# A change to a kernel

A Trainium2 kernel in Tile for eight cores. Each change is traced through the code before it is run; then its result is given, and at the end why.

## The inputs

From the reference program:

~~~python
kernel_name = 'mk_vit_tower_d1_tok_img1024_r4_2910c6'
~~~

The reference program's inputs, by name, type and shape, before any split over the cores:

~~~text
x: bfloat16 [32, 512, 256, 4]
L0_tok_weight: bfloat16 [256, 4]
L0_tok_weighted_sum: bfloat16 [256, 256]
L0_attn_Wq: bfloat16 [256, 256]
L0_attn_bq: bfloat16 [256]
L0_attn_Wk: bfloat16 [256, 256]
L0_attn_bk: bfloat16 [256]
L0_attn_Wv: bfloat16 [256, 256]
L0_attn_bv: bfloat16 [256]
L0_attn_Wo: bfloat16 [256, 256]
L0_attn_bo: bfloat16 [256]
L0_attn_Wpk: bfloat16 [256, 256]
L0_attn_bpk: bfloat16 [256]
L0_attn_Wpq: bfloat16 [256, 256]
L0_attn_bpq: bfloat16 [256]
L0_attn_rel_emb: bfloat16 [128, 256]
L0_attn_ln_g: bfloat16 [256]
L0_attn_ln_b: bfloat16 [256]
L0_ffn_router_w: bfloat16 [256, 8]
L0_ffn_router_b: bfloat16 [8]
L0_ffn_w1: bfloat16 [8, 256, 1024]
L0_ffn_b1: bfloat16 [8, 1024]
L0_ffn_w2: bfloat16 [8, 1024, 256]
L0_ffn_b2: bfloat16 [8, 256]
~~~

## The kernel

This version passes the check below. Parts that the changes do not touch are left out, as marked.

~~~python
import math
import numpy as np
import ml_dtypes
import concourse.bass as bass
from concourse.kernels.custom_comms import mesh
from concourse import mybir
F32 = mybir.dt.float32
BF = mybir.dt.bfloat16
U32 = mybir.dt.uint32
ALU = mybir.AluOpType
ACTF = mybir.ActivationFunctionType
AX = mybir.AxisListType
NPBF = ml_dtypes.bfloat16
GROUP = [list(range(8))]
def input_shard_spec():
    return {
        "x": (("core_a", "core_b", "hbm"), None, None, None),
        "L0_ffn_w1": (("core_a", "core_b", "hbm"), None, None),
        "L0_ffn_b1": (("core_a", "core_b", "hbm"), None),
        "L0_ffn_w2": (("core_a", "core_b", "hbm"), None, None),
        "L0_ffn_b2": (("core_a", "core_b", "hbm"), None),
    }
def _bucket(r):
    a = abs(r)
    if a <= 32:
        b = r
    else:
        b = (math.ceil(math.log(a / 32) / math.log(127 / 32) * 31 - 1e-5) + 32) * (1 if r > 0 else -1)
    return min(127, max(0, b + 64))
# ... lines 30 to 54 left out
def rstd(nc, t):
    nc.scalar.activation(out=t[:], in_=t[:], func=ACTF.Ln)
    nc.scalar.activation(out=t[:], in_=t[:], func=ACTF.Exp, scale=-0.5)
class K:
    pass
def load_consts(tc, k, pool, sp):
    nc = tc.nc
    cs = _consts()
    ident = cs.pop("ident")
    early = {n: cs.pop(n) for n in ("gx", "gy", "e2")}
    for group, where in (({"ident": ident}, pool), (early, sp), (cs, pool)):
        w = sum(v.shape[1] for v in group.values())
        t = where.tile([128, w], BF, name="c_" + next(iter(group)))
# ... lines 68 to 75 left out
    k.idf = pool.tile([128, 128], F32, name="c_idf")
    nc.gpsimd.tensor_copy(k.idf[:], k.ident)
def load_weights(tc, k, ins, pool):
    nc = tc.nc
    for n in ("Wq", "Wk", "Wv", "Wo", "Wpk", "Wpq"):
        t = pool.tile([128, 2, 256], BF, name="w_" + n)
        nc.gpsimd.dma_start(out=t[:], in_=ins["L0_attn_" + n][:, :].rearrange("(a p) f -> p a f", p=128))
        setattr(k, n, t)
def setup_tables(tc, k, ins, keep, sp):
    nc = tc.nc
    V = nc.vector
    if True:
        pp = k.pp
        rel = sp.tile([128, 256], BF, name="rel")
        nc.scalar.dma_start(out=rel[:], in_=ins["L0_attn_rel_emb"][:, :])
        bc = {}
        for n in ("ln_g", "ln_b", "bpk", "bpq"):
            t = sp.tile([128, 256], BF, name="bc_" + n)
            nc.scalar.dma_start(out=t[:], in_=ins["L0_attn_" + n][:].partition_broadcast(128))
            bc[n] = t
        st = sp.tile([128, 6], F32, name="st")
        mv = sp.tile([128, 2], F32, name="mv")
        V.bn_stats(out=st[:], in_=rel[:])
        V.bn_aggr(out=mv[:], in_=st[:])
        rs = sp.tile([128, 1], F32, name="rs")
        V.tensor_scalar(out=rs[:], in0=mv[:, 1:2], scalar1=1e-5, scalar2=None, op0=ALU.add)
        rstd(nc, rs)
        re0 = sp.tile([128, 256], F32, name="re0")
        V.tensor_scalar(out=re0[:], in0=rel[:], scalar1=mv[:, 0:1], scalar2=rs[:], op0=ALU.subtract, op1=ALU.mult)
        V.tensor_tensor(out=re0[:], in0=re0[:], in1=bc["ln_g"][:], op=ALU.mult)
        re = sp.tile([128, 256], BF, name="re")
# ... lines 107 to 110 left out
        pt = pp.tile([128, 4, 256], BF, name="pt", tag="sm")
        for a in range(2):
            nc.tensor.transpose(pt[:, 0, a * 128:(a + 1) * 128], re[:, a * 128:(a + 1) * 128], k.ident)
        reT = sp.tile([128, 256], BF, name="reT")
        V.tensor_copy(reT[:], pt[:, 0, :])
        P = {}
        for n in ("pk", "pq"):
            yield
            ps = pp.tile([128, 256], F32, name="ps_" + n, tag="sm")
            W = k.Wpk if n == "pk" else k.Wpq
            for a in range(2):
                nc.tensor.matmul(ps[:], reT[:, a * 128:(a + 1) * 128], W[:, a, :], start=(a == 0), stop=(a == 1))
            t = sp.tile([128, 256], BF, name="t_" + n)
            V.tensor_tensor(out=t[:], in0=ps[:], in1=bc["b" + n][:], op=ALU.add)
            P[n] = t
        k.tabX = nc.dram_tensor("tabX", [256, 512], BF)
        k.tabY = nc.dram_tensor("tabY", [16, 32, 512], BF)
        zr = sp.tile([128, 16, 136], BF, name="zr")
# ... lines 129 to 132 left out
        k.pds = [[nc.dram_tensor(f"pd{i}_{t}", [4, 128, 512], BF) for t in range(4)] for i in range(3)]
        dpk = sp.tile([128, 2], F32, name="dpk")
        for n, g, dram in (("pk", k.gx, k.tabX), ("pq", k.gy, k.tabY)):
            for a in range(2):
                yield
                yield
                ps = pp.tile([128, 512], F32, name="ps_tab", tag="sm")
                nc.tensor.matmul(ps[:], P[n][:, a * 128:(a + 1) * 128], g[:], start=True, stop=True)
                t = sp.tile([128, 512], BF, name="t_tab", bufs=2)
# ... lines 142 to 148 left out
        cols = sp.tile([128, 2, 3, 8], BF, name="cols")
        yield
        ps2 = pp.tile([128, 2, 2], F32, name="ps2", tag="sm")
        for a in range(2):
            nc.tensor.matmul(ps2[:, a, :], P["pq"][:, a * 128:(a + 1) * 128], k.e2, start=True, stop=True)
        pq2 = sp.tile([128, 2, 2], F32, name="pq2")
# ... lines 155 to 159 left out
        k.WqE = keep.tile([128, 2, 16, 32], BF, name="WqE")
        k.WkE = keep.tile([128, 2, 16, 32], BF, name="WkE")
# ... lines 162 to 164 left out
        for W, E, lo, hi in ((k.Wq, k.WqE, 0, 1), (k.Wk, k.WkE, 1, 3)):
# ... lines 166 to 168 left out
            wT = sp.tile([128, 2, 256], BF, name="wT" + nm)
            yield
            pt = pp.tile([128, 4, 256], BF, name="pt", tag="sm")
# ... lines 172 to 176 left out
            pe = pp.tile([128, 2, 16, 3], F32, name="pe", tag="sm")
# ... lines 178 to 184 left out
        bcol = sp.tile([128, 2, 2], BF, name="bcol")
# ... lines 186 to 188 left out
        pd = pp.tile([1, 3, 16, 4], F32, name="pd", tag="sm")
# ... lines 190 to 198 left out
        brow = sp.tile([128, 16, 4, 32], F32, name="brow")
        nc.scalar.dma_start(out=brow[0:96:32].rearrange("v h r d -> v (h r d)"), in_=bc0[:, :])
        brb = sp.tile([1, 2, 256], BF, name="brb")
# ... lines 202 to 209 left out
        bd = nc.dram_tensor("bext_rows", [48, 128], F32)
        nc.sync.dma_start(out=bd[:, :].rearrange("(v a) b -> v (a b)", v=3), in_=brow[0:96:32].rearrange("v h r d -> v (h r d)"))
        k.bext = keep.tile([128, 48], F32, name="bext")
        brt = sp.tile([48, 128], F32, name="brt")
# ... lines 214 to 218 left out
        pb = pp.tile([128, 48], F32, name="pb", tag="sm")
        nc.tensor.transpose(pb[:], brt[:], k.idf[0:48, 0:48])
        V.tensor_copy(k.bext[:], pb[:])
        k.rowm = keep.tile([128, 2], F32, name="rowm")
# ... lines 223 to 225 left out
        k.ksc = keep.tile([128, 2], F32, name="ksc")
# ... lines 227 to 231 left out
        k.WoP = keep.tile([128, 8, 256], BF, name="WoP")
        for b in range(4):
            nc.sync.dma_start(out=k.WoP[32 * b:32 * b + 32, :, :], in_=ins["L0_attn_Wo"][:, :].rearrange("(i r) o -> r i o", r=32))
        bvb = sp.tile([128, 2, 2], BF, name="bvb")
# ... lines 236 to 238 left out
        po = pp.tile([128, 2], F32, name="po", tag="sm")
# ... lines 240 to 242 left out
        k.bo2 = keep.tile([128, 2], F32, name="bo2")
# ... lines 244 to 247 left out
def put_values(nc, k, t, pv):
    src = pv[:].rearrange("p u (i o d) -> p u i o d", o=2, d=16)
    dst = k.Va[:, t:t + 2, :, :].rearrange("p u (i o) r -> p u i o r", o=2)
    for o in range(2):
        nc.scalar.copy(dst[:, :, :, o, 16 * o:16 * o + 16], src[:, :, :, o, :])
def tok_stage(tc, k, ins, sp, side):
    nc = tc.nc
    V = nc.vector
    T = nc.tensor
    pp = k.pp
    wd = sp.tile([128, 2, 4], F32, name="wd")
    V.tensor_copy(wd[:], k.wdb[:])
    wsT = sp.tile([128, 2, 256], BF, name="wsT")
# ... lines 261 to 263 left out
    def trans(c, n):
        if n == 0:
            xts[c] = sp.tile([128, 2, 4, 512], BF, name="xT", bufs=2)
        i, d = n // 4, n % 4
        if d % 2 == 0:
            pxs[c] = pp.tile([128, 1024], BF, name="px", bufs=2)
# ... lines 270 to 279 left out
    def mix(c, u):
        a, d = u // 4, u % 4
        cs = slice(c * 512, (c + 1) * 512)
        ph = pp.tile([128, 512], F32, name="ph", bufs=3)
        for i in range(2):
            T.matmul(ph[:], wsT[:, i, a * 128:(a + 1) * 128], xts[c][:, i, d, :], start=(i == 0), stop=(i == 1))
        if d == 0:
            nc.scalar.activation(out=k.hT[:, a, cs], in_=ph[:], func=ACTF.Copy, scale=wd[:, a, 0:1])
        else:
            V.scalar_tensor_tensor(out=k.hT[:, a, cs], in0=ph[:], scalar=wd[:, a, d:d + 1], in1=k.hT[:, a, cs], op0=ALU.mult, op1=ALU.add)
    def norm(c):
        cs = slice(c * 512, (c + 1) * 512)
        hb = sp.tile([128, 2, 512], BF, name="hb", bufs=2)
        sq = sp.tile([128, 2, 512], BF, name="sq", bufs=2)
        pm = pp.tile([128, 512], F32, name="pm")
        p2 = pp.tile([128, 512], F32, name="p2", tag="p2")
# ... lines 296 to 301 left out
        ms = sp.tile([128, 512], F32, name="ms", bufs=2)
        m2 = sp.tile([128, 512], F32, name="m2", bufs=2)
# ... lines 304 to 307 left out
        for a in range(2):
            xc = sp.tile([128, 512], F32, name="xc", bufs=2)
            nc.gpsimd.tensor_tensor(out=xc[:], in0=k.hT[:, a, cs], in1=ms[:], op=ALU.subtract)
            V.tensor_tensor(out=k.xh[:, a, cs], in0=xc[:], in1=m2[:], op=ALU.mult)
    def values(c, t):
        pv = pp.tile([128, 2, 256], F32, name="pv", tag="p2")
        for u in range(2):
            for a in range(2):
                o = c * 512 + (t + u) * 128
                T.matmul(pv[:, u, :], k.xh[:, a, o:o + 128], k.Wv[:, a, :], start=(a == 0), stop=(a == 1), skip_group_check=True)
        put_values(nc, k, c * 4 + t, pv)
    with tc.manual_schedule(engines={mybir.EngineType.PE}):
        pw = pp.tile([128, 1024], BF, name="px", bufs=2)
# ... lines 321 to 326 left out
        for c in range(4):
            for u in range(8):
                mix(c, u)
                if c < 3:
                    trans(c + 1, u)
                if c > 0 and u == 2:
                    norm(c - 1)
                if c > 1 and u < 2:
                    values(c - 2, 2 * u)
                next(side, None)
# ... lines 337 to 339 left out
def attention(tc, k, mode="plain", flag=None):
    nc = tc.nc
    V = nc.vector
    T = nc.tensor
# ... lines 344 to 346 left out
    with tc.sbuf_pool(name="atts", bufs=1) as sp, tc.psum_pool(name="attp", bufs=1) as pp:
        ALL = (0, 4)
        def project(W, h, bs, tag="prep"):
            p = pp.tile([128, 512], F32, name="prep", tag=tag)
            for a in range(2):
                for b in range(*bs):
                    T.matmul(p[32 * b:32 * b + 32, :], W[:, a, h, :], k.xh[:, a, b * 512:(b + 1) * 512], start=(a == 0), stop=(a == 1), skip_group_check=True)
            return p
        def prep_q(h, st, bs=ALL):
            pq = project(k.WqE, h, bs, "prep" if bs == ALL else "cx")
            if bs[0] == 0:
                st.qs = k.qs0 if h == 0 else sp.tile([128, 512], BF, name="qs", bufs=4)
# ... lines 359 to 368 left out
        def spread_q(h, st, bs):
            if bs[0] == 0:
                st.rep = sp.tile([128, 4, 512], BF, name="rep", bufs=2)
                st.Qd = sp.tile([128, 4, 512], BF, name="dgq", bufs=3)
            rep = st.rep
            n = bs[1] - bs[0]
            a0 = qd[h][:, :, :]
            nc.sync.dma_start(out=rep[:, bs[0]:bs[1], :].rearrange("p b t -> p (b t)"), in_=bass.AP(tensor=a0.tensor, offset=512 * bs[0], ap=[[0, 8], [2048, 16], [1, 512 * n]]))
            m = k.rmask
            mb = bass.AP(tensor=m.tensor, offset=m.offset, ap=[list(m.ap[0]), [0, 64], [1, 8]])
            for b in range(*bs):
                eng = V if h == 0 and b > 0 else nc.gpsimd
                eng.tensor_tensor(out=st.Qd[:, b, :].rearrange("p (g r) -> p g r", r=8), in0=rep[:, b, :].rearrange("p (g r) -> p g r", r=8), in1=mb, op=ALU.mult)
        def prep_k(h, st, bs=ALL):
            pk = project(k.WkE, h, bs)
            if bs[0] == 0:
                st.KR = k.KR0 if h == 0 else sp.tile([128, 512], BF, name="KR", bufs=4)
                st.KL = k.KL0 if h == 0 else sp.tile([128, 256], BF, name="KL", bufs=4)
                st.Y = sp.tile([128, 4, 4, 384], BF, name="Y", bufs=3)
            r = slice(32 * bs[0], 32 * bs[1])
            V.tensor_scalar(out=st.KR[r, :], in0=pk[r, :], scalar1=k.ksc[r, 0:1], scalar2=k.bext[r, 16 + h:17 + h], op0=ALU.mult, op1=ALU.add)
            if bs != ALL:
                nc.scalar.activation(out=st.KL[r, :], in_=pk[r, 256:512], func=ACTF.Identity, scale=k.ksc[r, 1:2], bias=k.bext[r, 32 + h:33 + h])
                return
            V.tensor_scalar(out=st.KL[r, :], in0=pk[r, 256:512], scalar1=k.ksc[r, 1:2], scalar2=k.bext[r, 32 + h:33 + h], op0=ALU.mult, op1=ALU.add)
        def tables(h):
            st = K()
            st.h = h
            st.TY = k.TY0 if h == 0 else sp.tile([128, 377], BF, name="TY", bufs=3)
            a0 = k.tabY[:, :, :]
            nc.sync.dma_start(out=st.TY[:], in_=bass.AP(tensor=a0.tensor, offset=h * 32 * 512, ap=[[0, 4], [512, 32], [1, 377]]))
            st.WX = k.WX0 if h == 0 else sp.tile([128, 504], BF, name="WX", bufs=3)
            a0 = k.tabX[:, :]
            nc.sync.dma_start(out=st.WX[:], in_=bass.AP(tensor=a0.tensor, offset=h * 16 * 512, ap=[[1, 8], [512, 16], [1, 504]]))
            return st
        def pmat(st, kt, b, out):
            T.matmul(out, st.KR[32 * b:32 * b + 32, kt * 128:(kt + 1) * 128], st.TY[32 * b:32 * b + 32, :], start=True, stop=True)
        def bank(i):
            return pp.tile([128, 4, 128], F32, name=f"ps{i}")[:].rearrange("p a b -> p (a b)")[:, 0:377]
        def pfast(st, bs):
            for kt in range(4):
                y = (k.ht, k.tl)[kt // 2][:].rearrange("p j b d -> p (j b d)")[:, 1508 * (kt % 2):1508 * (kt % 2) + 1508].rearrange("p (b v) -> p b v", b=4)
                tiles = [bank(b) for b in range(*bs) if kt % 2 == 0 or b not in (1, 2)]
                if kt % 2:
                    py = pp.tile([128, 2, 512], F32, name="py")
                    tiles[1:1] = [py[:, 0, 0:377], py[:, 1, 0:377]]
                for b in range(*bs):
                    pmat(st, kt, b, tiles[b])
                nc.scalar.copy(y[:, 0, :], tiles[0])
                if kt % 2:
                    V.tensor_copy(y[:, 1:3, :], py[:, :, 0:377])
                else:
                    V.tensor_copy(y[:, 1, :], tiles[1])
                    (nc.scalar.copy if bs != ALL else V.tensor_copy)(y[:, 2, :], tiles[2])
                if bs == ALL:
                    nc.scalar.copy(y[:, 3, :], tiles[3])
                pstore(st, kt, y, bs, False)
        def plast(st):
            y = sp.tile([128, 4, 377], BF, name="ysb", bufs=3)
            for kt in range(4):
                t = bank(kt)
                pmat(st, kt, 3, t)
                if kt % 2:
                    V.tensor_copy(y[:, kt, :], t)
                else:
                    nc.scalar.copy(y[:, kt, :], t)
                pstore(st, kt, y[:, kt:kt + 1, :], (3, 4), False)
        def pstage(st, kt, bp):
            if bp == 0:
                st.ysb = sp.tile([128, 4, 377], BF, name="ysb", bufs=3)
            py = pp.tile([128, 2, 512], F32, name="py")
            for i in range(2):
                b = 2 * bp + i
                T.matmul(py[:, i, 0:377], st.KR[32 * b:32 * b + 32, kt * 128:(kt + 1) * 128], st.TY[32 * b:32 * b + 32, :], start=True, stop=True)
            V.tensor_copy(st.ysb[:, 2 * bp:2 * bp + 2, :], py[:, :, 0:377])
            if bp == 1:
                pstore(st, kt, st.ysb, ALL, True)
        def pstore(st, kt, y, bs, reads):
            dram = k.pds[st.h % 3][kt]
            nc.sync.dma_start(out=dram[bs[0]:bs[1], :, 0:377].rearrange("b k v -> k b v"), in_=y[:, 0:bs[1] - bs[0], :])
            if reads:
                flush()
            j0, j1 = (128 if kt == 0 else 0), (256 if kt == 3 else 384)
            a0 = dram[:, :, :]
            k.later.append(lambda: nc.sync.dma_start(out=st.Y[:, kt, bs[0]:bs[1], j0:j1], in_=bass.AP(tensor=a0.tensor, offset=127 + j0 + 65536 * bs[0], ap=[[511, 128], [65536, bs[1] - bs[0]], [1, j1 - j0]])))
        def flush():
            todo, k.later = k.later, []
            for f in todo:
                f()
        groups = [
            (9, 0, [(0, 3), (1, 3), (3, 0), (3, 1)]),
            (1, 3, [(0, 1), (1, 2), (2, 3), (0, 2)]),
            (0, 4, [(0, 0), (1, 1), (2, 2), (3, 3)]),
            (-1, 3, [(1, 0), (2, 1), (3, 2), (2, 0)]),
        ]
        def qk(st, c, banks, late):
            for i in range(4):
                for b in range(4):
                    if ((b + c) % 4 == 0) != late:
                        continue
                    if i == 0:
                        banks[b] = pp.tile([128, 4, 128], F32, name=f"ps{b}")
                    kt, qt = groups[(b + c) % 4][2][i]
                    rows = slice(32 * b, 32 * b + 32)
                    lhsT = st.KL[rows, kt * 128 - 256:kt * 128 - 128] if qt < kt - 1 else st.KR[rows, kt * 128:(kt + 1) * 128]
                    T.matmul(banks[b][:, i, :], lhsT, st.qs[rows, qt * 128:(qt + 1) * 128], start=(i == 0), stop=True, skip_group_check=True)
        def bias(st, c, banks, mid):
            probs = [None] * 4
            kw = dict(start=False, stop=True, skip_group_check=True)
            for j in (1, 2, 0, 3):
                b = (j - c) % 4
                d, n, blocks = groups[j]
                if j == 0:
                    mid()
                ps = banks[b]
                if n:
                    kt0, qt0 = blocks[0]
                    for gl in range(16):
                        o = 8 * (16 * d + gl)
                        mv = st.Qd[:, b, :].rearrange("p (t q) -> p t q", q=128)[:, qt0:qt0 + n, 8 * gl:8 * gl + 8]
                        T.matmul(ps[:, 0:n, 8 * gl:8 * gl + 8], st.WX[:, 248 - o:376 - o], mv, **kw)
                    o = 128 * (d + 1)
                    T.matmul(ps[:, 0:n, :], k.ident, st.Y[:, kt0:kt0 + n, b, o:o + 128], **kw)
                if mode == "max":
                    for i, (kt, qt) in enumerate(blocks):
                        m = st.mx[:, b, qt * 128:(qt + 1) * 128]
                        V.tensor_tensor(out=m, in0=m, in1=ps[:, i, :], op=ALU.max)
                    continue
                pr = sp.tile([128, 4, 128], BF, name="pr", bufs=10)
                nc.scalar.activation(out=pr[:], in_=ps[:], func=ACTF.Exp, scale=scale)
                probs[b] = pr
            return probs
        def row_max(st):
            mc = sp.tile([128, 16], F32, name="mc", bufs=2)
            for b in range(4):
                mt = pp.tile([128, 4, 128], F32, name="cx")
                for qt in range(4):
                    T.transpose(mt[:, qt, :], st.mx[:, b, qt * 128:(qt + 1) * 128], k.idf[:])
                V.tensor_reduce(out=mc[:, 4 * b:4 * b + 4], in_=mt[:], axis=AX.X, op=ALU.max)
            mh = sp.tile([128, 2, 16], BF, name="mh", bufs=2)
            V.tensor_scalar(out=mc[:], in0=mc[:], scalar1=-1.0, scalar2=None, op0=ALU.mult)
            V.tensor_copy(mh[:, 0, :], mc[:])
            V.tensor_tensor(out=mh[:, 1, :], in0=mc[:], in1=mh[:, 0, :], op=ALU.subtract)
            mp = pp.tile([32, 128], BF, name="prep")
            T.transpose(mp[:], mh[:].rearrange("p i c -> p (i c)"), k.ident)
            mr = sp.tile([32, 128], BF, name="mr", bufs=2)
            V.tensor_copy(mr[:], mp[:])
            nc.sync.dma_start(out=k.mq[st.h, :, :, :].rearrange("i b (t q) -> (i b t) q", q=128), in_=mr[:])
        def ctx(st, c, probs):
            if mode == "max":
                if c == 3:
                    row_max(st)
                return
            if c == 0:
                st.cx = pp.tile([128, 512], F32, name="cx")
            for i in range(4):
                for b in range(4):
                    kt, qt = groups[(b + c) % 4][2][i]
                    T.matmul(st.cx[32 * b:32 * b + 32, qt * 128:(qt + 1) * 128], k.Va[:, b * 4 + kt, st.h, :], probs[b][:, i, :], start=(c == 0 and i == 0), stop=True, skip_group_check=True)
            if c == 3:
                cx = st.cx
                sh = sp.tile([128, 512], F32, name="sh")
                odd = st.h % 2
                V.stream_shuffle(out=sh[:], in_=cx[:], mask=shufs[odd])
                if mode == "plain":
                    k.later.append(lambda: nc.sync.dma_start(out=k.chk[:, st.h, :], in_=sh[0:128:32, :]))
                ls = sp.tile([128, 512], F32, name="ls")
                nc.scalar.activation(out=ls[:], in_=sh[:], func=ACTF.Ln)
                nc.scalar.activation(out=ls[:], in_=ls[:], func=ACTF.Exp, scale=-1.0)
                i = st.h // 2
                if odd:
                    cb = sp.tile([128, 512], BF, name="cb", bufs=2)
                    V.scalar_tensor_tensor(out=cb[:], in0=cx[:], scalar=k.rowm[:, 1:2], in1=ls[:], op0=ALU.mult, op1=ALU.mult)
                    eng = V if i == 7 else nc.gpsimd
                    eng.tensor_tensor(out=k.cn[:, i, :], in0=k.cn[:, i, :], in1=cb[:], op=ALU.add)
                else:
                    V.scalar_tensor_tensor(out=k.cn[:, i, :], in0=cx[:], scalar=k.rowm[:, 0:1], in1=ls[:], op0=ALU.mult, op1=ALU.mult)
        with tc.manual_schedule(engines={mybir.EngineType.PE, mybir.EngineType.SP, mybir.EngineType.Pool}):
            sts = {}
            k.later = []
            sts[0] = tables(0)
            prep_k(0, sts[0], (0, 3))
            prep_q(0, sts[0], (0, 3))
            pfast(sts[0], (0, 3))
            sts[1] = tables(1)
            k.later.pop(0)()
            prep_k(0, sts[0], (3, 4))
            prep_q(0, sts[0], (3, 4))
            plast(sts[0])
            flush()
            prep_k(1, sts[1])
            prep_q(1, sts[1])
            pfast(sts[1], ALL)
            def values(t, tag):
                pv = pp.tile([128, 2, 256], F32, name="pv", tag=tag)
                for u in range(2):
                    for a in range(2):
                        o = (t + u) * 128
                        T.matmul(pv[:, u, :], k.xh[:, a, o:o + 128], k.Wv[:, a, :], start=(a == 0), stop=(a == 1), skip_group_check=True)
                put_values(nc, k, t, pv)
            if mode == "plain":
                for t in (8, 10, 12, 14):
                    values(t, ("prep", "cx")[t // 2 % 2])
            todo = [(h, kt, bp) for h in range(2, 16) for kt in range(4) for bp in range(2)]
            def pnext():
                if not todo or 2 not in sts:
                    flush()
                else:
                    h, kt, bp = todo.pop(0)
                    pstage(sts[h], kt, bp)
            prev = None
            for h in range(16):
                st = sts[h]
                if mode == "max":
                    st.mx = sp.tile([128, 4, 512], F32, name="mx")
                    nc.gpsimd.memset(st.mx[:], -3.0e38)
                for c in range(4):
                    banks = {}
                    qk(st, c, banks, False)
                    pnext()
                    def mid():
                        qk(st, c, banks, True)
                        pnext()
                    probs = bias(st, c, banks, mid)
                    if prev is not None:
                        ctx(*prev)
                    prev = (st, c, probs)
                    if h + 2 < 16:
                        if c == 0:
                            sts[h + 2] = tables(h + 2)
                            prep_k(h + 2, sts[h + 2])
                        if c == 1:
                            prep_q(h + 2, sts[h + 2])
                    if mode == "plain" and c == 2 and 4 <= h < 12:
                        split(nc, k, (h - 4) // 4, (h - 4) % 4)
            ctx(*prev)
            flush()
            if mode != "max":
                return first_half(tc, k, pp, flag and (lambda pp: flag(tc, k, pp, sp)))
def split(nc, k, a, b):
    cs = slice(b * 512, (b + 1) * 512)
    G = nc.gpsimd
    G.tensor_scalar(out=k.hT[:, a, cs], in0=k.hT[:, a, cs], scalar1=k.bo2[:, a:a + 1], scalar2=None, op0=ALU.add)
    G.tensor_copy(k.hi[:, a, cs], k.hT[:, a, cs])
    G.tensor_tensor(out=k.lo[:, a, cs], in0=k.hT[:, a, cs], in1=k.hi[:, a, cs], op=ALU.subtract)
def out_proj(tc, k, pss, jj):
    T = tc.nc.tensor
    kw = dict(stop=True, skip_group_check=True)
    for b in range(4):
        for u in range(2):
            o = 512 * b + 128 * (2 * jj + u)
            for a in range(2):
                for i, x in enumerate((k.hi, k.lo)):
                    T.matmul(pss[b][:, u, a * 128:(a + 1) * 128], x[:, a, o:o + 128], k.ident, start=(u == 0 and a == 0 and i == 0), **kw)
    for i in range(8):
        for u in range(2):
            o = 128 * (2 * jj + u)
            for b in range(4):
                T.matmul(pss[b][:, u, :], k.cn[32 * b:32 * b + 32, i, o:o + 128], k.WoP[32 * b:32 * b + 32, i, :], start=False, **kw)
def first_half(tc, k, pp, flag):
    nc = tc.nc
    pss = [pp.tile([128, 4, 128], F32, name=f"ps{b}")[:].rearrange("p (u a) q -> p u (a q)", u=2) for b in range(4)]
    out_proj(tc, k, pss, 0)
    flagged = flag(pp) if flag else None
    for b in range(4):
        nc.vector.tensor_copy(k.h32[:, 0:2, b, :], pss[b])
        nc.scalar.copy(k.ht[:, 0:2, b, :], pss[b])
    return nc.values_load(flagged[0:1, 0:1], min_val=0, max_val=1) if flag else None
def unsafe(tc, k, pp, sp):
    nc = tc.nc
    V = nc.vector
    junk = sp.tile([128, 256], BF, name="chkj")
    cnt = sp.tile([128, 2], BF, name="chkc")
    c = k.chk[:].rearrange("p h t -> p (h t)")
    with nc.allow_low_precision(reason="integers up to 256"):
        V.tensor_scalar(out=junk[:], in0=c, scalar1=2.0 ** -60, scalar2=0.0, op0=ALU.is_ge, op1=ALU.add, accum_out=cnt[:, 0:1])
        V.tensor_scalar(out=junk[:], in0=c, scalar1=2.0 ** 60, scalar2=0.0, op0=ALU.is_le, op1=ALU.add, accum_out=cnt[:, 1:2])
    pf = pp.tile([128, 512], F32, name="prep")[:, 0:1]
    for i in range(2):
        nc.tensor.matmul(pf, k.ones, cnt[:, i:i + 1], start=(i == 0), stop=(i == 1))
    flag = sp.tile([128, 1], U32, name="flag")
    V.tensor_scalar(out=flag[:], in0=pf, scalar1=65535.5, scalar2=None, op0=ALU.is_lt)
    return flag
def front(tc, ins, k, keep, tail=None):
    nc = tc.nc
    nc.scalar.preload_act_table_set("natural_log_exp_and_others")
    k.ht = keep.tile([128, 4, 4, 256], BF, name="ht")
    with tc.sbuf_pool(name="mid", bufs=1) as mid:
        k.hT = mid.tile([128, 2, 2048], F32, name="hT")
        k.h32 = k.hT[:].rearrange("p a (j b d) -> p (a j) b d", j=2, d=256)
        k.xc = mid.tile([128, 8192], BF, name="xc_")
        k.xh = k.xc[:, 0:4096].rearrange("p (a t) -> p a t", a=2)
        k.cn = k.xc[:, 4096:8192].rearrange("p (i t) -> p i t", i=8)
        k.Va = mid.tile([128, 16, 16, 32], BF, name="Va")
        k.hl = mid.tile([128, 2, 2, 2048], BF, name="hl")
        k.hi, k.lo = k.hl[:, 0, :, :], k.hl[:, 1, :, :]
        k.tl = mid.tile([128, 4, 4, 256], BF, name="tl")
        k.bn = mid.tile([128, 16, 6], F32, name="bn")
        k.TY0 = mid.tile([128, 377], BF, name="TY0")
        k.WX0 = mid.tile([128, 504], BF, name="WX0")
        k.qs0 = mid.tile([128, 512], BF, name="qs0")
        k.KR0 = mid.tile([128, 512], BF, name="KR0")
        k.KL0 = mid.tile([128, 256], BF, name="KL0")
        k.chk = mid.tile([128, 16, 16], F32, name="chk")
        k.qd = [nc.dram_tensor(f"qd{h}", [32, 4, 512], BF) for h in range(16)]
        k.mq = nc.dram_tensor("mq", [16, 2, 4, 512], BF)
        with tc.sbuf_pool(name="pres", bufs=1) as sp, tc.psum_pool(name="pre", bufs=1) as k.pp:
            consts = load_consts(tc, k, keep, sp)
            next(consts)
            k.wsr = sp.tile([128, 2, 256], BF, name="wsr")
            nc.scalar.dma_start(out=k.wsr[:], in_=ins["L0_tok_weighted_sum"][:, :].rearrange("(a p) i -> p a i", p=128))
            k.wdb = sp.tile([128, 2, 4], BF, name="wdb")
            nc.scalar.dma_start(out=k.wdb[:], in_=ins["L0_tok_weight"][:, :].rearrange("(a p) d -> p a d", p=128))
            k.xs = []
            for c in range(4):
                xt = sp.tile([128, 4, 256, 4], BF, name="xt", bufs=4)
                nc.sync.dma_start(out=xt[:], in_=ins["x"][c, :, :, :].rearrange("(t p) i d -> p t i d", p=128))
                k.xs.append(xt)
                if c == 0:
                    for _ in consts:
                        pass
            load_weights(tc, k, ins, keep)
            nc.gpsimd.memset(k.Va[:], 1.0)
            tok_stage(tc, k, ins, sp, setup_tables(tc, k, ins, mid, sp))
        load_ffn(tc, k, ins, keep)
        bad = attention(tc, k, flag=unsafe)
        with tc.If(bad):
            attention(tc, k, "max")
            attention(tc, k, "shift")
        tail()
def load_ffn(tc, k, ins, keep):
    nc = tc.nc
    k.w1 = keep.tile([128, 2, 1024], BF, name="w1")
    nc.gpsimd.dma_start(out=k.w1[:], in_=ins["L0_ffn_w1"][0, :, :].rearrange("(a p) f -> p a f", p=128))
    k.w2 = keep.tile([128, 8, 256], BF, name="w2")
    nc.gpsimd.dma_start(out=k.w2[:], in_=ins["L0_ffn_w2"][0, :, :].rearrange("(a p) f -> p a f", p=128))
    b1 = keep.tile([128, 8], BF, name="b1b")
    nc.gpsimd.dma_start(out=b1[:], in_=ins["L0_ffn_b1"][0, :].rearrange("(a p) -> p a", p=128))
    k.b1 = keep.tile([128, 8], F32, name="b1")
    nc.gpsimd.tensor_copy(k.b1[:], b1[:])
    k.b2 = keep.tile([128, 256], BF, name="b2")
    nc.gpsimd.dma_start(out=k.b2[:], in_=ins["L0_ffn_b2"][0, :].partition_broadcast(128))
    k.rwb = keep.tile([128, 2, 8], BF, name="rwb")
    nc.gpsimd.dma_start(out=k.rwb[:], in_=ins["L0_ffn_router_w"][:, :].rearrange("(a p) e -> p a e", p=128))
    k.rb = keep.tile([128, 8], BF, name="rb")
    nc.gpsimd.dma_start(out=k.rb[:], in_=ins["L0_ffn_router_b"][:].partition_broadcast(128))
def bc(ap, dims):
    return bass.AP(tensor=ap.tensor, offset=ap.offset, ap=[list(ap.ap[0])] + dims)
def parts3(nc, sp, src, n):
    g = [sp.tile([128, n], BF, name=f"g{i}") for i in range(3)]
    r1 = sp.tile([128, n], F32, name="r1")
    nc.gpsimd.tensor_copy(g[0][:], src)
    nc.gpsimd.tensor_tensor(out=r1[:], in0=src, in1=g[0][:], op=ALU.subtract)
    nc.gpsimd.tensor_copy(g[1][:], r1[:])
    nc.gpsimd.tensor_tensor(out=g[2][:], in0=r1[:], in1=g[1][:], op=ALU.subtract)
    return g
def slots_short(tc, k, sp, pp, v, ix, w, sl):
    nc = tc.nc
    V = nc.vector
    N = v.shape[1]
    T = 7
    thr = sp.tile([128, T], F32, name="sthr")
    lo = sp.tile([128, 1], F32, name="slo")
    base_t = sp.tile([128, T], F32, name="sbt")
    cmp = sp.tile([128, T, N], BF, name="scmp")
    cnt = sp.tile([128, T], F32, name="scnt")
    nj = sp.tile([128, T], F32, name="snj")
    ns = sp.tile([128, 1], F32, name="sns")
    V.memset(lo[:], 0.0)
    step = 0.125
    V.tensor_scalar(out=thr[:], in0=k.iota[:, 1:T + 1], scalar1=step, scalar2=None, op0=ALU.mult)
    g = parts3(nc, sp, v[:], N)
    cf = sp.tile([128, N], BF, name="cf")
    for it in range(7):
        V.tensor_tensor(out=cmp[:], in0=bc(v[:], [[0, T], [1, N]]), in1=bc(thr[:], [[1, T], [0, N]]), op=ALU.is_ge)
        if it < 6:
            V.tensor_scalar(out=base_t[:], in0=k.iota[:, 1:T + 1], scalar1=step / 8, scalar2=lo[:], op0=ALU.mult, op1=ALU.add)
        pc = pp.tile([128, T, N], F32, name="pcs", tag="sm")
        nc.tensor.matmul(pc[:], k.ones, cmp[:], start=True, stop=True)
        if it < 3:
            V.max_index(out=ix[:, 8 * it:8 * it + 8], in_max=v[:, 8 * it:8 * it + 8], in_values=w[it])
        V.tensor_reduce(out=cnt[:], in_=pc[:], axis=AX.X, op=ALU.add)
        V.tensor_scalar(out=nj[:], in0=cnt[:], scalar1=511.5, scalar2=0.0, op0=ALU.is_ge, op1=ALU.add, accum_out=ns[:])
        if it < 6:
            V.scalar_tensor_tensor(out=thr[:], in0=bc(ns[:], [[0, T]]), scalar=step, in1=base_t[:], op0=ALU.mult, op1=ALU.add)
        V.scalar_tensor_tensor(out=lo[:], in0=ns[:], scalar=step, in1=lo[:], op0=ALU.mult, op1=ALU.add)
        step /= 8
    m = sp.tile([128, N], F32, name="sm_")
    rc = sp.tile([128, 2], BF, name="src")
    with nc.allow_low_precision(reason="integers up to 24"):
        V.tensor_scalar(out=m[:], in0=v[:], scalar1=lo[:], scalar2=0.0, op0=ALU.is_ge, op1=ALU.add, accum_out=rc[:, 0:1])
    V.tensor_scalar(out=rc[:, 1:2], in0=m[:, N - 1:N], scalar1=1024.0, scalar2=None, op0=ALU.mult)
    pb = pp.tile([128, 2], F32, name="spb", tag="sm")
    nc.tensor.matmul(pb[:, 0:1], k.ltri, rc[:, 0:1], start=True, stop=True)
    for i in range(2):
        nc.tensor.matmul(pb[:, 1:2], k.ones, rc[:, i:i + 1], start=(i == 0), stop=(i == 1))
    flag = sp.tile([128, 1], U32, name="sflag")
    pos = sp.tile([128, N], F32, name="spos")
    V.scalar_tensor_tensor(out=pos[:], in0=k.iota[:, 0:N], scalar=pb[:, 0:1], in1=m[:], op0=ALU.add, op1=ALU.mult)
    V.scalar_tensor_tensor(out=pos[:], in0=m[:], scalar=-1.0, in1=pos[:], op0=ALU.add, op1=ALU.add)
    bq = sp.tile([128, 3, N], F32, name="sbq")
    V.tensor_tensor(out=bq[:], in0=bc(pos[:], [[0, 3], [1, N]]), in1=bc(k.cut, [[1, 3], [0, N]]), op=ALU.is_ge)
    V.tensor_tensor(out=bq[:, 0, :], in0=bq[:, 0, :], in1=bq[:, 1, :], op=ALU.add)
    bqb = sp.tile([128, N], BF, name="sbqb")
    V.tensor_tensor(out=bqb[:], in0=bq[:, 0, :], in1=bq[:, 2, :], op=ALU.add)
    abb = sp.tile([128, N], BF, name="sabb")
    V.scalar_tensor_tensor(out=abb[:], in0=bqb[:], scalar=-128.0, in1=pos[:], op0=ALU.mult, op1=ALU.add)
    V.tensor_scalar(out=flag[:], in0=pb[:, 1:2], scalar1=512.0, scalar2=None, op0=ALU.not_equal)
    nc.gpsimd.tensor_copy(cf[:], ix[:])
    ohB = sp.tile([128, N, 4], BF, name="sohB")
    V.tensor_tensor(out=ohB[:], in0=bc(k.iota, [[0, N], [1, 4]]), in1=bc(bqb[:], [[1, N], [0, 4]]), op=ALU.is_equal)
    R = sp.tile([128, N, 5, 4], BF, name="sR")
    for i, x in enumerate((bc(cf[:], [[1, N], [0, 4]]), bc(k.part, [[0, N], [1, 4]]), bc(g[0][:], [[1, N], [0, 4]]), bc(g[1][:], [[1, N], [0, 4]]), bc(g[2][:], [[1, N], [0, 4]]))):
        nc.gpsimd.tensor_tensor(out=R[:, :, i, :], in0=ohB[:], in1=x, op=ALU.mult)
    pg = pp.tile([128, 20], F32, name="spg", tag="sm")
    for c in range(0, N, 8):
        oh = sp.tile([128, 8, 128], BF, name="soh", bufs=2)
# ... lines 786 to 790 left out
def slots_long(tc, k, pp, s, sl):
    nc = tc.nc
    V = nc.vector
    with tc.sbuf_pool(name="longs", bufs=1) as sp:
        T = 7
        lo = sp.tile([128, 1], F32, name="lo")
        V.memset(lo[:], 0.0)
        thr = sp.tile([128, T], F32, name="thr")
        base_t = sp.tile([128, T], F32, name="base_t")
        cnt = sp.tile([128, T], BF, name="cnt")
        junk = sp.tile([128, T, 128], BF, name="junk", tag="ohA", bufs=2)
        ns = sp.tile([128, 1], F32, name="ns")
        nj = sp.tile([128, T], F32, name="nj")
        half = sp.tile([128, 128], BF, name="half")
        nc.gpsimd.memset(half[:], -0.5)
        off = sp.tile([128, T], BF, name="off")
# ... lines 807 to 810 left out
        for it in range(10):
# ... lines 812 to 820 left out
            pc = pp.tile([128, T], F32, name="pc", tag="sm")
# ... lines 822 to 829 left out
        m = sp.tile([128, 128], F32, name="m")
        V.tensor_scalar(out=m[:], in0=s, scalar1=lo[:], scalar2=None, op0=ALU.is_ge)
        inc = sp.tile([128, 128], F32, name="inc")
        V.tensor_tensor_scan(out=inc[:], data0=k.ones, data1=m[:], initial=0.0, op0=ALU.mult, op1=ALU.add)
        rc = sp.tile([128, 1], BF, name="rc")
        V.tensor_copy(rc[:], inc[:, 127:128])
        pb = pp.tile([128, 1], F32, name="pbase", tag="sm")
        nc.tensor.matmul(pb[:], k.ltri, rc[:], start=True, stop=True)
        base = sp.tile([128, 1], F32, name="base")
        V.tensor_copy(base[:], pb[:])
        pos = sp.tile([128, 128], F32, name="pos")
        V.scalar_tensor_tensor(out=pos[:], in0=inc[:], scalar=base[:], in1=m[:], op0=ALU.add, op1=ALU.mult)
        V.tensor_scalar(out=pos[:], in0=pos[:], scalar1=-1.0, scalar2=None, op0=ALU.add)
        bq = sp.tile([128, 3, 128], F32, name="bq")
# ... lines 844 to 846 left out
        bqb = sp.tile([128, 128], BF, name="bqb")
        V.tensor_tensor(out=bqb[:], in0=bq[:, 0, :], in1=bq[:, 2, :], op=ALU.add)
        ab = sp.tile([128, 128], F32, name="ab")
        V.scalar_tensor_tensor(out=ab[:], in0=bqb[:], scalar=-128.0, in1=pos[:], op0=ALU.mult, op1=ALU.add)
        abb = sp.tile([128, 128], BF, name="abb")
        V.tensor_scalar(out=abb[:], in0=ab[:], scalar1=200.0, scalar2=None, op0=ALU.min)
        ohB = sp.tile([128, 128, 4], BF, name="ohB")
        V.tensor_tensor(out=ohB[:], in0=bc(k.iota, [[0, 128], [1, 4]]), in1=bc(bqb[:], [[1, 128], [0, 4]]), op=ALU.is_equal)
        g = parts3(nc, sp, s, 128)
        R = sp.tile([128, 128, 5, 4], BF, name="R")
        for i, v in enumerate((bc(k.iota, [[1, 128], [0, 4]]), bc(k.part, [[0, 128], [1, 4]]), bc(g[0][:], [[1, 128], [0, 4]]), bc(g[1][:], [[1, 128], [0, 4]]), bc(g[2][:], [[1, 128], [0, 4]]))):
            V.tensor_tensor(out=R[:, :, i, :], in0=ohB[:], in1=v, op=ALU.mult)
        pg = pp.tile([128, 5, 4], F32, name="pg", tag="sm")
        for c in range(0, 128, 8):
            ohA = sp.tile([128, 8, 128], BF, name="ohA", bufs=2)
# ... lines 862 to 865 left out
def post(tc, ins, outs, k):
    nc = tc.nc
    V = nc.vector
    out2 = outs[0][:, :, :].rearrange("b s d -> (b s) d")
    outv = out2.rearrange("(r b j p) d -> j p r b d", r=8, b=4, j=4)
    with tc.sbuf_pool(name="posts", bufs=1) as sp, tc.psum_pool(name="postp", bufs=1) as pp:
        pS = pp.tile([128, 8], F32, name="pS", tag="sm")
        for a in range(2):
            nc.tensor.matmul(pS[:], k.mean, k.rwb[:, a, :], start=(a == 0), stop=(a == 1))
        rwf = sp.tile([128, 2, 8], F32, name="rwf")
        rwc = sp.tile([128, 2, 16], BF, name="rwc")
# ... lines 877 to 880 left out
        pl = pp.tile([128, 16, 16], F32, name="pl")
        bufs = [sp.tile([128, 8, 4, 256], BF, name="eh")[:]]
# ... lines 883 to 885 left out
        def gather(jj, stream):
            outs_ = [bufs[j].rearrange("p r b d -> p r (b d)") for j in jj]
            with tc.collective(replica_groups=GROUP, shared_outs=outs_, sems=len(jj), stream=stream) as cc:
                incs = [cc.remote_dma_broadcast_einops(o, k.ht[:, j, :, :].rearrange("p b d -> p (b d)"), remote_sem=r, repeat="R P F -> S P R F") for j, o, r in zip(jj, outs_, cc.sems)]
                for o, r, i in zip(outs_, cc.sems, incs):
                    cc.wait_inc(r, i, acquire=[o])
        def logits(j, bp):
            pt = pp.tile([128, 2, 4, 128], BF, name="pt", bufs=2)
            for i in range(2):
                for a in range(2):
                    for n, x in enumerate((k.ht, k.tl)):
                        nc.tensor.transpose(pt[:, i, 2 * n + a, :], x[:, j, 2 * bp + i, a * 128:(a + 1) * 128], k.ident)
            tT = sp.tile([128, 2, 4, 128], BF, name="tT", bufs=3)
            if bp == 0:
                nc.scalar.copy(tT[:], pt[:])
            else:
                V.tensor_copy(tT[:], pt[:])
            for i in range(2):
                t = 4 * (2 * bp + i) + j
                for a in range(2):
                    nc.tensor.matmul(pl[:, t, :], tT[:, i, a, :], rwc[:, a, :], start=(a == 0), stop=True, skip_group_check=True)
# ... lines 907 to 911 left out
        for j in range(2):
            for b in range(4):
                V.bn_stats(out=k.bn[:, 4 * b + j, :], in_=k.h32[:, j, b, :])
            for bp in range(2):
                logits(j, bp)
        pss = [pp.tile([128, 2, 256], F32, name=f"wo{b}", tag=("px", "ph")[b // 2], bufs=2) for b in range(4)]
        out_proj(tc, k, pss, 1)
# ... lines 919 to 922 left out
        for j in range(2, 4):
            for b in range(4):
                V.bn_stats(out=k.bn[:, 4 * b + j, :], in_=pss[b][:, j - 2, :])
            for bp in range(2):
                logits(j, bp)
        lg = sp.tile([128, 16, 16], F32, name="lg")
        V.tensor_copy(lg[:], pl[:])
        mv = sp.tile([128, 16, 2], F32, name="mvh")
        for t in range(16):
            V.bn_aggr(out=mv[:, t, :], in_=k.bn[:, t, :])
        rs = sp.tile([128, 16], F32, name="rs2")
        V.tensor_scalar(out=rs[:], in0=mv[:, :, 1], scalar1=1e-5, scalar2=None, op0=ALU.add)
        rstd(nc, rs)
        z = sp.tile([128, 16, 8], F32, name="z")
# ... lines 937 to 939 left out
        mx = sp.tile([128, 16], F32, name="mx")
        V.tensor_reduce(out=mx[:], in_=z[:], axis=AX.X, op=ALU.max)
        V.tensor_tensor(out=z[:], in0=z[:], in1=bc(mx[:], [[1, 16], [0, 8]]), op=ALU.subtract)
        ez = sp.tile([128, 16, 8], F32, name="ez")
# ... lines 944 to 946 left out
        sc = sp.tile([128, 8, 16], F32, name="sc")
        V.tensor_tensor(out=sc[:].rearrange("p e t -> p t e"), in0=ez[:], in1=bc(mx[:], [[1, 16], [0, 8]]), op=ALU.mult)
        scx = sp.tile([128, 8, 16], F32, name="scx")
        mesh.tile_mesh_alltoall_device(tc, scx[:], sc[:], replica_groups=GROUP, stream="s")
        gather((3,), "h3")
        seen = nc.dram_tensor("seen", [128, 4], F32)
# ... lines 953 to 958 left out
        N = 24
        v = sp.tile([128, N], F32, name="v")
        ix = sp.tile([128, N], U32, name="ix")
        w = [s] + [sp.tile([128, 128], F32, name=f"rest{i}")[:] for i in range(2)]
# ... lines 963 to 966 left out
        sl = sp.tile([128, 5, 4], F32, name="sl")
# ... lines 968 to 970 left out
        idf = sp.tile([128, 4], F32, name="idf")
        V.scalar_tensor_tensor(out=idf[:], in0=sl[:, 0, :], scalar=128.0, in1=sl[:, 1, :], op0=ALU.mult, op1=ALU.add)
        idb = sp.tile([128, 8], BF, name="idb")
        idu = idb[:].bitcast(U32)
        V.tensor_copy(idu, idf[:])
        G = sp.tile([128, 4], F32, name="G")
        V.tensor_tensor(out=G[:], in0=sl[:, 3, :], in1=sl[:, 4, :], op=ALU.add)
        V.tensor_tensor(out=G[:], in0=G[:], in1=sl[:, 2, :], op=ALU.add)
        pay = sp.tile([128, 4, 256], BF, name="pay")
        ida = sp.tile([128, 8, 8], BF, name="ida")
        every = [sp.tile([128, 8, 256], BF, name=f"every{j}") for j in range(4)]
# ... lines 982 to 984 left out
        xT = sp.tile([128, 2, 512], BF, name="xT2")
        xgs = []
        for j in range(4):
            xg = sp.tile([128, 256], BF, name="xg", bufs=4)
# ... lines 989 to 991 left out
        for j in range(4):
            xg = xgs[j]
            st = sp.tile([128, 6], F32, name="st2", bufs=4)
            mv = sp.tile([128, 2], F32, name="mv2", bufs=4)
            V.bn_stats(out=st[:], in_=xg[:])
            V.bn_aggr(out=mv[:], in_=st[:])
            r = sp.tile([128, 1], F32, name="r2", bufs=4)
            V.tensor_scalar(out=r[:], in0=mv[:, 1:2], scalar1=1e-5, scalar2=None, op0=ALU.add)
            rstd(nc, r)
            xn = sp.tile([128, 256], BF, name="xn", bufs=4)
            V.tensor_scalar(out=xn[:], in0=xg[:], scalar1=mv[:, 0:1], scalar2=r[:], op0=ALU.subtract, op1=ALU.mult)
            pxs.append(xn)
        with tc.manual_schedule(engines={mybir.EngineType.PE}):
            hot = pp.tile([128, 256], F32, name="hot", tag="pt", bufs=2)
            for j, n in ((0, 9), (1, 5), (2, 4), (3, 2)):
                for i in range(n):
                    nc.tensor.matmul(hot[:], k.ident, xgs[j][:], start=True, stop=True, skip_group_check=True)
                px = pp.tile([128, 2, 128], BF, name="px", bufs=2)
# ... lines 1010 to 1012 left out
            h1 = sp.tile([128, 8, 512], BF, name="h1")
            for f in range(8):
                ph = pp.tile([128, 512], F32, name="ph", tag=("ph", "px")[f // 2 % 2], bufs=2)
# ... lines 1016 to 1021 left out
            for j in range(4):
                po = pp.tile([128, 256], F32, name="po", tag=("pt", "ph")[j % 2], bufs=2)
                for f in range(8):
                    nc.tensor.matmul(po[:], h1[:, f, j * 128:(j + 1) * 128], k.w2[:, f, :], start=(f == 0), stop=(f == 7))
                eo = sp.tile([128, 256], F32, name="eo", bufs=2)
# ... lines 1027 to 1032 left out
        tm = sp.tile([128, 8, 4], U32, name="tm")
        V.tensor_scalar(out=tm[:], in0=idv, scalar1=127, scalar2=None, op0=ALU.bitwise_and)
        tf = sp.tile([128, 8, 4], BF, name="tf")
        V.tensor_copy(tf[:], tm[:])
        pe = pp.tile([1, 2, 8, 4], F32, name="pends", tag="sm")
        for i, col in enumerate((0, 127)):
            nc.tensor.matmul(pe[:, i, :, :], k.ident[:, col:col + 1], tf[:], start=True, stop=True, skip_group_check=True)
        ends = sp.tile([1, 2, 8, 4], F32, name="ends")
        V.tensor_copy(ends[:], pe[:])
        hit = sp.tile([1, 7, 2], F32, name="hit")
        V.tensor_tensor(out=hit[:], in0=ends[:, 1, 1:8, 0:2], in1=ends[:, 0, 0:7, 2:4], op=ALU.is_ge)
        hits = sp.tile([1, 1], F32, name="hits")
        V.tensor_reduce(out=hits[:], in_=hit[:].rearrange("p a b -> p (a b)"), axis=AX.X, op=ALU.add)
        clear = sp.tile([1, 1], U32, name="clear")
# ... lines 1047 to 1051 left out
        def scatter(free):
            done = []
            for e in range(8):
                for j in range(4):
                    d = nc.gpsimd.indirect_dma_start(out=out2, out_offset=bass.IndirectOffsetOnAxis(ap=idv[:, e, j:j + 1], axis=0), in_=every[j][:, e, :], in_offset=None, compute_op=ALU.add)
                    for f, i, g in done:
                        if free(e - f, j, i):
                            tc.declare_no_dep(d.ins, g.ins, reason="distinct tokens")
                    done.append((e, j, d))
        with tc.If(fast) as cond:
            scatter(lambda n, j, i: n == 0 or n == 1 and i >= j + 2)
        with cond.Else():
            scatter(lambda n, j, i: n == 0)
def kernel(tc, ins, outs):
    with tc.sbuf_pool(name="keep", bufs=1) as keep:
        k = K()
        front(tc, ins, k, keep, lambda: post(tc, ins, outs, k))
~~~

## The check

Each version is built for the chip and then run in the instruction-level simulator with its race detector on. The run must end, and the outputs must be finite and agree with the reference within bounds. A version can fail by a data race, a semaphore race, a deadlock, NaN or inf, wrong values, a read of memory that it has not written, or a refusal by the build. The simulator fills memory that was never written with NaN and refuses most reads of bytes that still belong to an earlier tile. Tile gives a tile its slot at its first write; tiles of one tag take their slots in the order in which the code first writes them, while other ready work may be reordered; a deadlock over slots is found when the kernel is built.

## Change 1, to the kernel above

~~~diff
--- before.py
+++ after.py
@@ -571,11 +571,11 @@
                     values(t, ("prep", "cx")[t // 2 % 2])
             todo = [(h, kt, bp) for h in range(2, 16) for kt in range(4) for bp in range(2)]
             def pnext():
-                if not todo or 2 not in sts:
+                if not todo or h == 0:
                     flush()
                 else:
-                    h, kt, bp = todo.pop(0)
-                    pstage(sts[h], kt, bp)
+                    i, kt, bp = todo.pop(0)
+                    pstage(sts[i], kt, bp)
             prev = None
             for h in range(16):
                 st = sts[h]
~~~

### Trace

1. The single hunk edits `pnext` inside `attention`. The guard `2 not in sts` becomes `h == 0`. The popped name `h` becomes `i`, and `pstage(sts[i], kt, bp)` follows it. The calls affected reach tags `ysb`, `py` and `Y`, the DRAM tensors `k.pds`, and the list `k.later`. No shape or pool size is altered.

2. Does the name `h` resolve? With the local assignment gone, `h` in `pnext` is a free variable of `attention`, bound by `for h in range(16)` before the first call. The comprehension building `todo` has its own scope. The guard therefore reads the current head, and the naming is sound.

3. Schedule before the edit. `pnext` runs twice per `c`, once after `qk(..., False)` and once in `mid`. At h=0, c=0, head 2 has no entry, so both calls flush; `sts[2] = tables(2)` follows. Head 2 then takes six calls at h=0 (c=1..3, kt 0..2) and two at h=1, c=0 (kt 3). Its last deferred load is flushed at h=1, c=1 in `mid`, well ahead of h=2.

4. Schedule after the edit. All eight calls at h=0 flush. At h=1, c=0 pops (2,0,0) and (2,0,1); c=1 pops kt 1; c=2 pops kt 2; c=3 pops (2,3,0) and, in `mid`, (2,3,1). Count: 15*8 = 120 calls remain for 112 entries, so all entries are consumed, with head 15 finishing at h=14. The count closes; the timing of each load does not yet.

5. When are bytes put in `st.Y`? `pstore` issues the store to `k.pds`, then with `reads` true calls `flush()`, and only afterwards does `k.later.append(lambda: ... out=st.Y[:, kt, ...])`. Each load thus waits for the next flush. For head 2: kt 0 loads at h=1, c=1 `mid`; kt 1 at c=2 `mid`; kt 2 at c=3 `mid`. The kt 3 load is appended at c=3 `mid` and remains in `k.later`.

6. Which call next drains it? After h=1, c=3 `mid` come the remainder of `bias`, `ctx(*prev)` for c=2, and the loop end; none flushes. At h=2, c=0, `qk` runs, then `pnext` pops (3,0,0): `bp == 0` creates `ysb` and multiplies, with no `pstore`, hence no flush. The following `pnext` sits in `mid`; it pops (3,0,1), reaches `pstore`, and flushes the kt 3 load of head 2.

7. Does anything read `Y[:, 3]` before that `mid`? `bias` walks `for j in (1, 2, 0, 3)` and calls `mid()` only at `j == 0`. At j=1, group 1 has n=3, kt0=0, so kt 0..2 are read, all issued. At j=2, c=0: b=2, d=0, n=4, kt0=0, o=128, giving `st.Y[:, 0:4, 2, 128:256]`. That slice includes kt 3, whose load has not been issued in program order.

8. Can a dependency rescue it? Tile orders accesses as traced, so the later DMA becomes a write after the matmul's read; the matmul is not made to wait for it. PE and SP are both in `manual_schedule`, each keeping its own code order too. No data race results: the order is fixed, but the wrong way round.

9. What lies there? `Y` has `bufs=3`, and heads 0, 1 and 2 are its first three tiles, so head 2 has a slot of its own. Only its kt 0..2 parts have been written; the kt 3 bytes were never written as this tile and hold either fill or remnants of the pool `pres`. Could an omitted line flush? The gap in `prep_q` is run at c=1 only, outside the interval of step 6. `qk`, `bias`, `ctx` and `pstage` are printed whole there.

10. Remaining places. Later heads repeat the fault: head 3 at h=3, c=0 reads kt 3 from the slot head 0 used. `KR` and `TY` for head i exist when staged, since `tables(2)` and `prep_k(2, ...)` run at h=0, c=0. `pds[i % 3]` is reused three heads apart, after the earlier loads. No new slot cycle appears.

11. Weighing: the j=2 matmul of head 2, c=0 precedes the write of `Y[:, 3]` on every schedule, in the plain attention pass that always runs. Forecast: the first failure is a read of bytes this tile has not written. NaN further along would only be its consequence.

Verdict before the run: it reads memory that it has not written, or goes out of bounds (chance of passing: 3 in 100).

### Result

The version read memory that it had not written, or went out of bounds.

~~~text
concourse.bass_interp.WorkerFailure: Worker process crashed during simulation: 1 (exit code 1), 2 (exit code 1), 3 (exit code 1), 4 (exit code 1), 5 (exit code 1), 6 (exit code 1), 7 (exit code 1), 8 (exit code 1)
Worker 1 raised RuntimeError: Attempt to read data for sbuf tensor Y_1100 (id: 127) accessed memory that's potentially conflicting with
- xt_136 (line 684, id: 27)
(The other workers' errors are in this exception's `raised`, and on stderr.)
~~~

## Trying a fix

Step 7 found it: head 2's bias reads kt 3 of Y before the load still held in k.later. Y_1100 is such a Y tile; the bytes refused still belong to xt_136, made at line 684 in pool pres, one of step 9's two possibilities.

~~~diff
--- before.py
+++ after.py
@@ -576,4 +576,6 @@
                 else:
                     i, kt, bp = todo.pop(0)
+                    if kt == 0 and bp == 0:
+                        flush()
                     pstage(sts[i], kt, bp)
             prev = None
~~~

For heads 2 to 14 the first pnext at c=0 now issues the kt 3 load before bias reads it; head 15 finds todo empty and flushes anyway. The load's store is already issued, and Y's three slots cover the live heads, so no slot cycle is expected. The left-out part of prep_q likely defers work too, but its flush at c=2 does not move. That leaves a small risk. Chance of passing: 90 in 100.

The patched version passed the check.

The pass confirms that issuing the kt 3 load before `bias` removes the fault; the patched version was not run on a chip. It cures the fault and keeps the later staging. It gives up one slack: that load no longer sits behind the next head's first store in SP order. The forecast guessed at left-out lines of `prep_q`. `max` and `shift` use the same `pnext`, so the added flush stands in them too; they run only if `bad` is set, and the result does not show whether it was.

## Why change 1 failed

The rule that decides the case: Tile orders a read and a later write of the same bytes as the code issues them, so a load issued after its reader cannot supply it. This comes from the code's issue order and from the stated check against reading an earlier tile's bytes. Before the change, staging from h=0, c=1 protected these lines, because head 2's last load was issued during h=1.

By the code a chip would be harmed too: the matmul would add leftover bytes as bias (not run).

The trace in hindsight. Step 7 decided it, with steps 5 and 6. Two claims are too wide. Step 9: "run at c=1 only"; `prep_q` is also called three times before the head loop, still outside the interval. Step 10: "Later heads repeat the fault"; heads 3 to 14 do, but at h=15 `todo` is empty and the first `pnext` flushes before `bias`. Step 4's count holds: 112 entries over 120 calls. The result settles step 9's doubt between fill and remnants of `pres`: they were remnants. Step 9 also touched left-out lines of `prep_q`, but did not rest on them. The repeat in heads 3 to 14 was not seen in a run of its own; the patched version's flush covers those heads too.

To carry over. When a change moves the stages or flushes of a software pipeline whose loads are deferred to a later flush, trace the last piece of an item, for the first item and for a later one, to the call that actually issues its load, and compare that point with the first consumer, including its position inside the loop body.
